# A change to a kernel

A Trainium2 kernel in raw Bass. Each change is traced through the code before it is run; then its result is given, and at the end why.

## The inputs

From the reference program:

~~~python
kernel_name = 'mk_adj_resnorm_d2_adj_r2_2b12ed'
_drawn_inputs = setup_inputs
def setup_inputs(seed: int=0):
    np.random.seed(seed)
    _w = jnp.asarray
    def _rec_inputs():
        import jax
        import jax.numpy as jnp
        _gk = jax.random.key(seed)
        x = -0.000929 + 1 * jax.random.normal(jax.random.fold_in(_gk, 1), (2048, 128), jnp.float32)
        _w = (1.0 + jnp.arange(2048, dtype=jnp.float32)) ** (-0.5)
        _w = _w / _w.mean()
        _pij = jnp.clip(0.000976562 * _w[:, None] * _w[None, :], 0.0, 1.0)
        _a = jax.random.uniform(jax.random.fold_in(_gk, 2), (2048, 2048)) < _pij
        _a = jnp.logical_or(_a, jnp.eye(2048, dtype=bool))
        _af = _a.astype(jnp.float32)
        _af = _af * jax.random.uniform(jax.random.fold_in(_gk, 3), (2048, 2048), jnp.float32, 0.05, 1)
        adj = _af
        return (x, adj)
    x, adj = _rec_inputs()
    def _L0_gnn_setup():
        import jax, jax.numpy as jnp
        import numpy as np
        N = 4096
        D = 128
        key = jax.random.key(seed)
        kx, ka, kw1, kw2 = jax.random.split(key, 4)
        x = jax.random.normal(kx, (N, D), dtype=jnp.float32)
        A = jax.random.uniform(ka, (N, N), dtype=jnp.float32)
        s = 0.05
        W1 = jax.random.normal(kw1, (D, D), dtype=jnp.float32) * s
        b1 = jnp.zeros((D,), dtype=jnp.float32)
        W2 = jax.random.normal(kw2, (D, D), dtype=jnp.float32) * s
        b2 = jnp.zeros((D,), dtype=jnp.float32)
        return {'x': x, 'A': A, 'W1': W1, 'b1': b1, 'W2': W2, 'b2': b2}
    _L0_gnn_all = _L0_gnn_setup()
    _L0_gnn_in = {k: v for k, v in _L0_gnn_all.items() if k in ('W1', 'b1', 'W2', 'b2')}
    del _L0_gnn_all
    def _L1_gnn_setup():
        import jax, jax.numpy as jnp
        import numpy as np
        N = 4096
        F_IN = 128
        FILTERS = 128
        EDGE_PROB = 0.004
        key = jax.random.key(seed)
        k_x, k_a, k_w1, k_w2, k_w3 = jax.random.split(key, 5)
        x = jax.random.normal(k_x, (N, F_IN), dtype=jnp.float32)
        A = (jax.random.uniform(k_a, (N, N)) < EDGE_PROB).astype(jnp.float32)
        scale = 1.0 / np.sqrt(F_IN)
        W1 = jax.random.normal(k_w1, (F_IN, FILTERS), dtype=jnp.float32) * scale
        W2 = jax.random.normal(k_w2, (F_IN, FILTERS), dtype=jnp.float32) * scale
        W3 = jax.random.normal(k_w3, (F_IN, FILTERS), dtype=jnp.float32) * scale
        return {'x': x, 'A': A, 'W1': W1, 'W2': W2, 'W3': W3}
    _L1_gnn_all = _L1_gnn_setup()
    _L1_gnn_in = {k: v for k, v in _L1_gnn_all.items() if k in ('W1', 'W2', 'W3')}
    del _L1_gnn_all
    return {'x': x, 'adj': adj, 'L0_gnn_W1': _L0_gnn_in['W1'], 'L0_gnn_b1': _L0_gnn_in['b1'], 'L0_gnn_W2': _L0_gnn_in['W2'], 'L0_gnn_b2': _L0_gnn_in['b2'], 'L1_gnn_W1': _L1_gnn_in['W1'], 'L1_gnn_W2': _L1_gnn_in['W2'], 'L1_gnn_W3': _L1_gnn_in['W3']}
def setup_inputs(seed=0):
    import zlib
    import numpy as np
    out = dict(_drawn_inputs(seed))
    spreads = {'L0_gnn_b1': (0.0, 0.1), 'L0_gnn_b2': (0.0, 0.1)}
    factors = {}
    for name, (base, spread) in spreads.items():
        noise = np.random.default_rng([zlib.crc32(name.encode()), seed]).standard_normal(out[name].shape)
        drawn = base * np.exp(spread * noise) if base else spread * noise
        out[name] = jnp.asarray(drawn.astype(out[name].dtype))
    for name, factor in factors.items():
        out[name] = (out[name] * factor).astype(out[name].dtype)
    return out
~~~

## The kernel

This version passes the check below. Lines that stand in the diff are not repeated here, as marked.

~~~python
from contextlib import ExitStack
import concourse.bass as bass
from concourse import mybir
P = 128
N = 2048
D = 128
TILES = N // P
CHUNK = 512
CHUNKS = N // CHUNK
TPC = CHUNK // P
# ... lines 11 to 63 stand in the diff
            at = place[0]
            size = 4
            for n in shape[1:]:
                size *= n
            place[0] += (size + 31) // 32 * 32
            return nc.alloc_sbuf_tensor_at(name, shape, dt, offset=at)
        def psum(name, shape, dt=F32):
            return ctx.enter_context(nc.psum_tensor(name, shape, dt))
# ... lines 72 to 77 stand in the diff
        ring_high = sb("ring_high", [P, RING, CHUNK], F32R)
        ring_low = sb("ring_low", [P, RING, CHUNK], F32R)
        operand_high = sb("operand_high", [P, 2, TILES, D], F32R)
        operand_low = sb("operand_low", [P, 2, TILES, D], F32R)
# ... lines 82 to 122 stand in the diff
        last_hop_groups = [slice(c * TPC, (c + 1) * TPC) for c in range(CHUNKS - 1)]
# ... lines 124 to 163 stand in the diff
        def _(pool):
            nc.gpsimd.memset(ident[:], 0.0).then_inc(ident_zero, 1)
            pool.wait_ge(ident_zero, 1)
            nc.gpsimd.affine_select(out=ident[:], in_=ident[:], compare_op=ALU.not_equal, fill=1.0, base=0,
# ... lines 168 to 282 stand in the diff
            def evacuate(hop, c):
# ... lines 284 to 451 stand in the diff
    from concourse.bass_utils import run_bass_kernel_spmd
# ... lines 453 to 462 stand in the diff
    ins = [nc.dram_tensor(name, a.shape, F32, kind="ExternalInput").ap() for name, a in arrays.items()]
    out_rows = nc.dram_tensor("out_rows", (P, TILES, D), F32, kind="ExternalOutput").ap()
    graph_layers(nc, *ins, out_rows)
    r = run_bass_kernel_spmd(nc, [arrays], core_ids=[0])
    return np.asarray(r.results[0]["out_rows"]).transpose(1, 0, 2).reshape(N, D)
~~~

## The check

Each version is built for the chip and then run in the instruction-level simulator with its race detector on. The run must end, and the outputs must be finite and agree with the reference within bounds. A version can fail by a data race, a semaphore race, a deadlock, NaN or inf, wrong values, a read of memory that it has not written, or a refusal by the build. The simulator fills memory that was never written with NaN and refuses most reads of bytes that still belong to an earlier tile. The race detector takes semaphore waits and drains, with what follows from them, as order. Queue order serves between TensorE's matmuls and transposes, except in the row-tile case below; on another engine it does not order a compute instruction's write after an earlier compute instruction's read, whatever the distance. It also counts as data races, when nothing orders them, two engines on one PSUM bank and 32-partition quadrant, reads included; two matmuls from different row tiles of one tiling mode into one bank and quadrant; and two Pool instructions in which different Q7 cores both read or both write the same 16 partitions, the cores being counted from each operand's start partition. A wait on an engine's compute instruction covers its earlier compute instructions. Most reads of SBUF or PSUM bytes last written under another tensor's name are refused, padding included.

## Change 1, to the kernel above

~~~diff
--- before.py
+++ after.py
@@ -11,53 +11,59 @@
 GROUPS = 4
 STREAMED = TILES // GROUPS - 1
 BLOCKS = GROUPS * STREAMED
-STEPS = CHUNKS * TILES
-STREAMS = CHUNKS * BLOCKS
 RING = 4
 HOPS = 5
 NORMED = (1, 4)
-WEIGHTED = (0, 2, 3, 4)
-TURNED = (1, 2, 3)
-NORM_STEPS = 4
 HALVES = 2
 EPS = 1e-5
+WIDE = TILES
+X_GROUPS = ((0, 1), (1, 4), (4, 8), (8, 12), (12, 16))
+WARM = 9
 F32 = mybir.dt.float32
 F32R = mybir.dt.float32r
 ALU = mybir.AluOpType
 ACT = mybir.ActivationFunctionType
-W1, W2, B1, B2 = 0, D, 2 * D, 2 * D + 1
-V1 = B2 + 1
-V2, V3, PARAMS = V1 + D, V1 + 2 * D, V1 + 3 * D
-def hop_order(hop):
-    if hop == 0:
-        return [(c, k) for c in range(CHUNKS) for k in range(TILES)]
+W2, B1, B2 = 0, D, D + 1
+V3 = B2 + 1
+PARAMS = V3 + D
+def tile_order(hop):
+    if hop != 2:
+        return [(hop, c, k) for c in range(CHUNKS) for k in range(TILES)]
     early = TILES - TPC
-    order = [(c, k) for c in (0, 1) for k in range(early)]
-    order += [(c, k) for c in (0, 1) for k in range(early, TILES)]
-    return order + [(c, k) for c in (2, 3) for k in range(TILES)]
-ORDER = [hop_order(hop) for hop in range(HOPS)]
-POST_AFTER = (4, 8, 4, 4)
-LIFT_AFTER, SECOND_AFTER = 3, 7
+    order = [(hop, c, k) for c in (0, 1) for k in range(early)]
+    order += [(hop, c, k) for c in (0, 1) for k in range(early, TILES)]
+    return order + [(hop, c, k) for c in (2, 3) for k in range(TILES)]
+def wide_after(hop, c):
+    return {(2, 0): 9, (2, 1): 11}.get((hop, c), 7)
+def all_steps():
+    order = [step for hop in range(HOPS) for step in tile_order(hop)]
+    after = {order.index((hop, c, TILES - 1)) + wide_after(hop, c): (hop, c, WIDE)
+             for hop in (2, 3) for c in range(CHUNKS)}
+    steps = []
+    for at, step in enumerate(order):
+        steps.append(step)
+        if at in after:
+            steps.append(after[at])
+    return steps
+STEPS = all_steps()
 def streamed(k):
     return k % (STREAMED + 1) != STREAMED
 def end_of(hop, c):
-    return hop * STEPS + ORDER[hop].index((c, TILES - 1)) + 1
+    return STEPS.index((hop, c, TILES - 1)) + 1
 def post_step(hop, c):
-    return end_of(hop, c) + (SECOND_AFTER if hop == 0 else POST_AFTER[c])
-def lift_step(c):
-    return end_of(0, c) + LIFT_AFTER
-def streams_before(step):
-    hop, at = min(step // STEPS, HOPS - 1), step
-    return hop * STREAMS + sum(streamed(k) for _, k in ORDER[hop][:at - hop * STEPS])
+    return end_of(hop, c) + (8 if (hop, c) == (2, 1) else 4)
+BEFORE = [0]
+for _, _, _k in STEPS:
+    BEFORE.append(BEFORE[-1] + streamed(_k))
+ITEMS = BEFORE[-1]
+OVERHANG = 8
 def chunk_ends(n):
     return [(hop, c) for hop in range(HOPS) for c in range(CHUNKS)
-            if (hop, c) != (HOPS - 1, CHUNKS - 1) and streams_before(end_of(hop, c)) + RING == n]
-def lifts(n):
-    return [c for c in range(CHUNKS) if streams_before(lift_step(c)) + RING == n]
+            if (hop, c) != (HOPS - 1, CHUNKS - 1) and BEFORE[end_of(hop, c)] + RING == n]
 def posts(n, later):
     return [(hop, c) for hop in range(HOPS) for c in range(CHUNKS)
-            if (hop, c) != (HOPS - 1, CHUNKS - 1) and streams_before(post_step(hop, c)) + RING + later == n]
-def graph_layers(nc: bass.Bass, a_t, x_rows, params, out_rows):
+            if (hop, c) != (HOPS - 1, CHUNKS - 1) and BEFORE[post_step(hop, c)] + RING + later == n]
+def graph_layers(nc: bass.Bass, a_t, lead_in, x_rows, params, lifts, out_rows):
     with ExitStack() as ctx:
         place = [2048]
         def sb(name, shape, dt=F32):
@@ -72,6 +78,8 @@
         def sem(name):
             return ctx.enter_context(nc.semaphore(name))
         adj = sb("adj", [P, CHUNKS, BLOCKS, CHUNK])
+        lead_blocks = range(BLOCKS - 5, BLOCKS)
+        lead = nc.alloc_sbuf_tensor_at("lead", [P, 1 + TILES, D], F32, offset=place[0] - 5 * CHUNK * 4)
         resident_high = sb("resident_high", [P, CHUNKS, GROUPS, CHUNK], F32R)
         resident_raw = nc.alloc_sbuf_tensor_at("resident_raw", [P, CHUNKS, GROUPS, CHUNK], F32, offset=place[0])
         resident_low = sb("resident_low", [P, CHUNKS, GROUPS, CHUNK], F32R)
@@ -82,41 +90,53 @@
         nodes = sb("nodes", [P, TILES, D])
         chunk_t = sb("chunk_t", [P, CHUNK])
         par = sb("par", [P, PARAMS])
+        lift_high = sb("lift_high", [P, 2, D], F32R)
+        lift_raw = nc.alloc_sbuf_tensor_at("lift_raw", [P, 2, D], F32, offset=place[0])
+        lift_low = sb("lift_low", [P, 2, D], F32R)
         ident = sb("ident", [P, P])
         stats = sb("stats", [P, TPC, 6])
         moments = sb("moments", [P, TPC, 2])
         variance = sb("variance", [P, TPC])
+        neg_mean = sb("neg_mean", [P, TPC])
         exponent = sb("exponent", [P, TPC])
         rstd = sb("rstd", [P, TPC])
-        sums = psum("sums", [P, CHUNKS, CHUNK])
-        lifted = psum("lifted", [P, CHUNK])
+        shift = sb("shift", [P, TPC])
+        filters = psum("filters", [P, CHUNKS, CHUNK])
+        pair = psum("pair", [P, 2, CHUNK])
         turned = psum("turned", [P, TPC, D])
         weighted = psum("weighted", [P, TPC, D])
         adj_in = [[sem(f"adj_in{c}_{n}") for n in range(BLOCKS)] for c in range(CHUNKS)]
         resident_in = [[sem(f"resident_in{c}_{j}") for j in range(GROUPS)] for c in range(CHUNKS)]
-        x_in = [sem(f"x_in{g}") for g in range(CHUNKS)]
+        lead_sems = [sem(f"lead_in{g}") for g in range(len(X_GROUPS))]
         layer_0_in = sem("layer_0_in")
+        x_in = sem("x_in")
+        lifts_in = sem("lifts_in")
         layer_1_in = sem("layer_1_in")
+        warm_ready = sem("warm_ready")
         ident_zero = sem("ident_zero")
         ident_ready = sem("ident_ready")
+        first_multiplied = sem("first_multiplied")
         high_ready = sem("high_ready")
         low_ready = sem("low_ready")
         high_used = sem("high_used")
         low_used = sem("low_used")
         resident_high_ready = sem("resident_high_ready")
         resident_low_ready = sem("resident_low_ready")
+        lift_high_ready = sem("lift_high_ready")
+        lift_low_ready = sem("lift_low_ready")
         chunk_summed = sem("chunk_summed")
         chunk_evacuated = sem("chunk_evacuated")
-        chunk_lifted = sem("chunk_lifted")
-        chunk_relued = sem("chunk_relued")
         post_multiplied = sem("post_multiplied")
         operand_high_ready = sem("operand_high_ready")
         operand_low_ready = sem("operand_low_ready")
-        products_added = sem("products_added")
         residual_added = sem("residual_added")
-        norm_step = sem("norm_step")
+        stats_ready = sem("stats_ready")
+        moments_ready = sem("moments_ready")
+        variance_ready = sem("variance_ready")
         exponent_ready = sem("exponent_ready")
         rstd_ready = sem("rstd_ready")
+        shift_ready = sem("shift_ready")
+        normalised = sem("normalised")
         out_stored = sem("out_stored")
         block = ctx.enter_context(nc.Block())
         half_tiles = TPC // HALVES
@@ -124,40 +144,52 @@
         last_hop_groups += [slice(t, t + half_tiles) for t in range(TILES - TPC, TILES, half_tiles)]
         last_banks = [weighted, turned]
         whole_groups = len(NORMED) * CHUNKS - 1
-        def measured(n):
-            if isinstance(n, int) and n > whole_groups:
-                return measured(n - 1) + NORM_STEPS - 1
-            return n * NORM_STEPS + 3
-        def applied(n):
-            if n < whole_groups:
-                return n * NORM_STEPS + NORM_STEPS
-            return measured(whole_groups + HALVES - 1) + n - whole_groups + 1
-        def added(hop, c):
-            return (hop - 2) * CHUNKS + c + 1
+        def sums_of(hop, c):
+            if hop in (0, 1, 4):
+                return filters[:, c, :]
+            if hop == 2:
+                return filters[:, 3, :] if c == 2 else pair[:, c % 3, :]
+            return pair[:, (c + 1) % 2, :]
+        def operands(hop, c):
+            return len(X_GROUPS) + hop * CHUNKS + c + 1
+        def residuals(hop, c):
+            return NORMED.index(hop) * CHUNKS + c + 1
+        def x_bank(g):
+            return turned if g % 2 else weighted
         @block.sync
         def _(sp):
             def load(c, k):
                 j, i = k // (STREAMED + 1), k % (STREAMED + 1)
                 if i < STREAMED:
                     n = j * STREAMED + i
+                    if c == CHUNKS - 1 and n == lead_blocks[0]:
+                        sp.wait_ge(first_multiplied, len(X_GROUPS))
                     sp.dma_start(adj[:, c, n, :], a_t[c, :, k, :]).then_inc(adj_in[c][n], 16)
                 else:
                     sp.dma_start(resident_raw[:, c, j, :], a_t[c, :, k, :]).then_inc(resident_in[c][j], 16)
-            for k in range(TILES):
-                if k % TPC == 0:
-                    g = k // TPC
-                    part = slice(g * TPC, (g + 1) * TPC)
-                    sp.dma_start(nodes[:, part, :], x_rows[:, part, :]).then_inc(x_in[g], 16)
+            def lead_part(g):
+                first, last = X_GROUPS[g]
+                part = slice(first + (g > 0), last + 1)
+                sp.dma_start(lead[:, part, :], lead_in[:, part, :]).then_inc(lead_sems[g], 16)
+            lead_part(0)
+            for k in range(1, TILES):
+                if k == 1:
+                    lead_part(1)
+                elif k % TPC == 2 and k // TPC + 2 < len(X_GROUPS):
+                    lead_part(k // TPC + 2)
+                elif k == TILES - TPC:
+                    sp.dma_start(par[:, W2:V3], params[:, W2:V3]).then_inc(layer_0_in, 16)
                 load(0, k)
-            sp.dma_start(par[:, W1:V1], params[:, W1:V1]).then_inc(layer_0_in, 16)
             for c in range(1, CHUNKS):
                 for k in range(TILES):
                     if streamed(k):
                         sp.wait_ge(adj_in[c - 1][k // (STREAMED + 1) * STREAMED + k % (STREAMED + 1)], 16)
                     load(c, k)
-            sp.dma_start(par[:, V1:], params[:, V1:]).then_inc(layer_1_in, 16)
+            sp.dma_start(nodes[:], x_rows[:]).then_inc(x_in, 16)
+            sp.dma_start(lift_raw[:], lifts[:]).then_inc(lifts_in, 16)
+            sp.dma_start(par[:, V3:], params[:, V3:]).then_inc(layer_1_in, 16)
             for n, tiles in enumerate(last_hop_groups):
-                sp.wait_ge(norm_step, applied(CHUNKS + n))
+                sp.wait_ge(normalised, CHUNKS + n + 1)
                 sp.dma_start(out_rows[:, tiles, :], nodes[:, tiles, :]).then_inc(out_stored, 16)
             sp.wait_ge(out_stored, 16 * len(last_hop_groups))
         @block.gpsimd
@@ -168,115 +200,113 @@
                                     pattern=[[-1, P]], channel_multiplier=1).then_inc(ident_ready, 1)
             nc.gpsimd.memset(exponent[:], -0.5).then_inc(exponent_ready, 1)
             pool.wait_ge(exponent_ready, 1)
-            for n in range(whole_groups):
-                pool.wait_ge(norm_step, measured(n))
-                nc.gpsimd.tensor_tensor(rstd[:], variance[:], exponent[:], ALU.pow).then_inc(rstd_ready, 1)
-            for half in range(HALVES):
-                part = slice(half * half_tiles, (half + 1) * half_tiles)
-                pool.wait_ge(norm_step, measured(whole_groups + half))
+            def root(n, part):
+                pool.wait_ge(variance_ready, n + 1)
                 nc.gpsimd.tensor_tensor(rstd[:, part], variance[:, part], exponent[:, part], ALU.pow
                                         ).then_inc(rstd_ready, 1)
+            for n in range(whole_groups):
+                if n:
+                    pool.wait_ge(normalised, n)
+                root(n, slice(0, TPC))
+                pool.wait_ge(rstd_ready, n + 1)
+                nc.gpsimd.tensor_tensor(shift[:], neg_mean[:], rstd[:], ALU.mult).then_inc(shift_ready, 1)
+            pool.wait_ge(normalised, whole_groups)
+            for half in range(HALVES):
+                root(whole_groups + half, slice(half * half_tiles, (half + 1) * half_tiles))
         @block.tensor
         def _(pe):
-            def lift(c):
-                pe.wait_ge(chunk_evacuated, c + 1)
-                if c == 0:
+            def first_products(g):
+                pe.wait_ge(lead_sems[g], 16)
+                if g >= 2:
+                    pe.wait_ge(operand_low_ready, g - 1)
+                first, last = X_GROUPS[g]
+                for t in range(first, last):
+                    done = nc.tensor.matmul(x_bank(g)[:, t - first, :], lead[:, 1 + t, :], lead[:, 0, :],
+                                            start=True, stop=True)
+                done.then_inc(first_multiplied, 1)
+            def bank_free(hop, c):
+                if hop == 0 and c == 0:
+                    pe.wait_ge(operand_low_ready, len(X_GROUPS))
+                elif hop in (0, 2, 3) and c > 0:
+                    pe.wait_ge(operand_low_ready, operands(hop, c - 1))
+                elif hop in NORMED and c > 0:
+                    pe.wait_ge(residual_added, residuals(hop, c - 1))
+                elif hop == 2:
+                    pe.wait_ge(residual_added, CHUNKS)
+            def post(hop, c):
+                pe.wait_ge(chunk_evacuated, hop * CHUNKS + c + 1)
+                if (hop, c) == (1, 0):
+                    pe.wait_ge(ident_ready, 1)
+                elif (hop, c) == (3, 0):
+                    pe.wait_ge(layer_1_in, 16)
+                elif (hop, c) == (0, 0):
                     pe.wait_ge(layer_0_in, 16)
-                else:
-                    pe.wait_ge(chunk_relued, c)
-                nc.tensor.matmul(lifted[:], par[:, W1:W1 + D], chunk_t[:], start=True, stop=True
-                                 ).then_inc(chunk_lifted, 1)
-            def weighted_free(hop, c):
-                if hop == 0 and c > 0:
-                    pe.wait_ge(operand_low_ready, CHUNKS + c)
-                elif hop == 2 and c == 0:
-                    pe.wait_ge(operand_low_ready, 2 * CHUNKS)
-                elif hop >= 2:
-                    pe.wait_ge(products_added, added(hop, c) - 1)
-            def turned_free(hop, c):
-                if hop == 1 and c > 0:
-                    pe.wait_ge(residual_added, c)
-                elif hop == 2 and c == 0:
-                    pe.wait_ge(residual_added, CHUNKS)
-                elif hop >= 2:
-                    pe.wait_ge(operand_low_ready, (hop + 1) * CHUNKS + c)
-            def post(hop, c):
-                if hop == 0:
-                    pe.wait_ge(chunk_relued, c + 1)
-                else:
-                    pe.wait_ge(chunk_evacuated, hop * CHUNKS + c + 1)
-                if hop == 1 and c == 0:
-                    pe.wait_ge(ident_ready, 1)
-                if hop == 2 and c == 0:
-                    pe.wait_ge(layer_1_in, 16)
-                if hop in WEIGHTED:
-                    weighted_free(hop, c)
-                if hop in TURNED:
-                    turned_free(hop, c)
+                bank_free(hop, c)
                 for t in range(TPC):
                     tile = chunk_t[:, t * P:(t + 1) * P]
-                    if hop in TURNED:
+                    if hop in (0, 3):
+                        w = V3 if hop else W2
+                        last = nc.tensor.matmul(weighted[:, t, :], tile, par[:, w:w + D], start=True, stop=True)
+                    else:
                         last = nc.tensor.transpose(turned[:, t, :], tile, ident[:])
-                    if hop in WEIGHTED:
-                        w = {0: W2, 2: V1, 3: V2, 4: V3}[hop]
-                        last = nc.tensor.matmul(weighted[:, t, :], tile, par[:, w:w + D], start=True, stop=True)
                 last.then_inc(post_multiplied, 1)
-            def low_product(hop, n, c, k):
+            def tile_products(hop, c, k, n):
                 j, i = k // (STREAMED + 1), k % (STREAMED + 1)
+                if k == WIDE:
+                    bank = filters[:, c, :]
+                    y_high, y_low = lift_high[:, hop - 2, :], lift_low[:, hop - 2, :]
+                    first, last = hop == 2, False
+                    if (hop, c) == (2, 0):
+                        pe.wait_ge(lift_low_ready, 1)
+                else:
+                    bank = sums_of(hop, c)
+                    y_high, y_low = operand_high[:, hop % 2, k, :], operand_low[:, hop % 2, k, :]
+                    first, last = k == 0 and hop != 4, k == TILES - 1
                 if i < STREAMED:
-                    a_low = ring_low[:, n % RING, :]
+                    a_high, a_low = ring_high[:, n % RING, :], ring_low[:, n % RING, :]
+                    pe.wait_ge(high_ready, n + 1)
+                else:
+                    a_high, a_low = resident_high[:, c, j, :], resident_low[:, c, j, :]
+                    if hop == 0:
+                        pe.wait_ge(resident_high_ready, c * GROUPS + j + 1)
+                nc.tensor.matmul(bank, y_low, a_high, start=first, stop=False)
+                used = nc.tensor.matmul(bank, y_high, a_high, start=False, stop=False)
+                if i < STREAMED:
+                    used.then_inc(high_used, 1)
                     pe.wait_ge(low_ready, n + 1)
-                else:
-                    a_low = resident_low[:, c, j, :]
-                    if hop == 0:
-                        pe.wait_ge(resident_low_ready, c * GROUPS + j + 1)
-                used = nc.tensor.matmul(sums[:, c, :], operand_high[:, hop % 2, k, :], a_low,
-                                        start=False, stop=(k == TILES - 1))
+                elif hop == 0:
+                    pe.wait_ge(resident_low_ready, c * GROUPS + j + 1)
+                used = nc.tensor.matmul(bank, y_high, a_low, start=False, stop=last)
                 if i < STREAMED:
                     used.then_inc(low_used, 1)
-                return used
-            def visits(step):
-                for c in range(CHUNKS):
-                    if lift_step(c) == step:
-                        lift(c)
-                for hop in range(HOPS):
-                    for c in range(CHUNKS):
-                        if post_step(hop, c) == step:
-                            post(hop, c)
+                if k == TILES - 1:
+                    used.then_inc(chunk_summed, 1)
+            pe.wait_ge(warm_ready, 1)
+            for _ in range(WARM):
+                nc.tensor.matmul(turned[:, 0, :], chunk_t[:, 0:P], chunk_t[:, 0:P], start=True, stop=True)
             n = 0
-            for hop in range(HOPS):
-                behind = None
-                for at, (c, k) in enumerate(ORDER[hop]):
-                    visits(hop * STEPS + at)
-                    if c == 0 and k % TPC == 0:
-                        pe.wait_ge(operand_low_ready, hop * CHUNKS + k // TPC + 1)
-                    j, i = k // (STREAMED + 1), k % (STREAMED + 1)
-                    y_high, y_low = operand_high[:, hop % 2, k, :], operand_low[:, hop % 2, k, :]
-                    if i < STREAMED:
-                        a_high = ring_high[:, n % RING, :]
-                        pe.wait_ge(high_ready, n + 1)
-                    else:
-                        a_high = resident_high[:, c, j, :]
-                        if hop == 0:
-                            pe.wait_ge(resident_high_ready, c * GROUPS + j + 1)
-                    nc.tensor.matmul(sums[:, c, :], y_high, a_high, start=(k == 0), stop=False)
-                    used = nc.tensor.matmul(sums[:, c, :], y_low, a_high, start=False, stop=False)
-                    if i < STREAMED:
-                        used.then_inc(high_used, 1)
-                    if behind is not None:
-                        low_product(hop, *behind)
-                    behind = (n, c, k)
-                    if k == TILES - 1:
-                        low_product(hop, *behind).then_inc(chunk_summed, 1)
-                        behind = None
-                    n += i < STREAMED
-            pe.wait_ge(products_added, added(HOPS - 1, CHUNKS - 1) - 1)
+            for at, (hop, c, k) in enumerate(STEPS):
+                for h in range(HOPS):
+                    for chunk in range(CHUNKS):
+                        if (h, chunk) != (HOPS - 1, CHUNKS - 1) and post_step(h, chunk) == at:
+                            post(h, chunk)
+                if hop == 0 and c == 0:
+                    for g, (first, _) in enumerate(X_GROUPS):
+                        if max(first - 2, 0) == k or (first == 1 and k == 0):
+                            first_products(g)
+                    for g, (first, _) in enumerate(X_GROUPS):
+                        if first == k:
+                            pe.wait_ge(operand_low_ready, g + 1)
+                elif c == 0 and k % TPC == 0 and k != WIDE:
+                    pe.wait_ge(operand_low_ready, operands(hop - 1, k // TPC))
+                tile_products(hop, c, k, n)
+                n += streamed(k)
+            pe.wait_ge(residual_added, residuals(HOPS - 1, CHUNKS - 2))
             for half in range(HALVES):
                 pe.wait_ge(chunk_evacuated, HOPS * CHUNKS + half)
                 for t in range(half_tiles):
                     k = half * half_tiles + t
-                    last = nc.tensor.matmul(last_banks[half][:, t, :], chunk_t[:, k * P:(k + 1) * P],
-                                            par[:, V3:V3 + D], start=True, stop=True)
+                    last = nc.tensor.transpose(last_banks[half][:, t, :], chunk_t[:, k * P:(k + 1) * P], ident[:])
                 last.then_inc(post_multiplied, 1)
         @block.scalar
         def _(act):
@@ -284,168 +314,186 @@
                 act.wait_ge(chunk_summed, hop * CHUNKS + c + 1)
                 if hop or c:
                     act.wait_ge(post_multiplied, hop * CHUNKS + c)
+                sums = sums_of(hop, c)
+                if hop < 2:
+                    if (hop, c) == (0, 0):
+                        act.wait_ge(layer_0_in, 16)
+                    b = B2 if hop else B1
+                    nc.scalar.activation(chunk_t[:], sums, ACT.Relu, bias=par[:, b:b + 1]).then_inc(chunk_evacuated, 1)
+                elif hop < 4:
+                    nc.scalar.activation(chunk_t[:], sums, ACT.Copy).then_inc(chunk_evacuated, 1)
+                else:
+                    nc.scalar.activation(chunk_t[:], sums, ACT.Copy, scale=1.0 / 3.0).then_inc(chunk_evacuated, 1)
+            def operand_tiles(hop, c):
+                part = slice(c * TPC, (c + 1) * TPC)
                 if hop == 1:
-                    nc.scalar.activation(chunk_t[:], sums[:, c, :], ACT.Relu, bias=par[:, B2:B2 + 1]
-                                         ).then_inc(chunk_evacuated, 1)
-                else:
-                    nc.scalar.activation(chunk_t[:], sums[:, c, :], ACT.Copy).then_inc(chunk_evacuated, 1)
-            def relu(c):
-                act.wait_ge(layer_0_in, 16)
-                act.wait_ge(chunk_lifted, c + 1)
-                nc.scalar.activation(chunk_t[:], lifted[:], ACT.Relu, bias=par[:, B1:B1 + 1]).then_inc(chunk_relued, 1)
-            def operand_tiles(hop, c):
-                if hop == 1:
-                    act.wait_ge(norm_step, (c + 1) * NORM_STEPS)
-                    source = nodes[:, c * TPC:(c + 1) * TPC, :]
+                    act.wait_ge(normalised, c + 1)
+                    source = nodes[:, part, :]
                 else:
                     act.wait_ge(post_multiplied, hop * CHUNKS + c + 1)
-                    source = weighted[:] if hop == 0 else turned[:]
-                nc.scalar.activation(operand_high[:, (hop + 1) % 2, c * TPC:(c + 1) * TPC, :], source, ACT.Copy
+                    source = turned[:] if hop == 2 else weighted[:]
+                nc.scalar.activation(operand_high[:, (hop + 1) % 2, part, :], source, ACT.Copy
                                      ).then_inc(operand_high_ready, 1)
             def x_tiles(g):
-                part = slice(g * TPC, (g + 1) * TPC)
-                act.wait_ge(x_in[g], 16)
-                nc.scalar.activation(operand_high[:, 0, part, :], nodes[:, part, :], ACT.Copy
+                first, last = X_GROUPS[g]
+                act.wait_ge(first_multiplied, g + 1)
+                nc.scalar.activation(operand_high[:, 0, first:last, :], x_bank(g)[:, 0:last - first, :], ACT.Copy
                                      ).then_inc(operand_high_ready, 1)
+            def norm_apply(hop, c):
+                act.wait_ge(shift_ready, residuals(hop, c))
+                for t in range(TPC):
+                    tile = nodes[:, c * TPC + t, :]
+                    last = nc.scalar.activation(tile, tile, ACT.Identity, bias=shift[:, t:t + 1],
+                                                scale=rstd[:, t:t + 1])
+                last.then_inc(normalised, 1)
             def visits(n):
                 for hop, c in chunk_ends(n):
                     evacuate(hop, c)
-                for c in lifts(n):
-                    relu(c)
                 for hop, c in posts(n, 0):
                     if hop in (0, 2, 3):
                         operand_tiles(hop, c)
+                for hop, c in posts(n, 5):
+                    if hop in NORMED:
+                        norm_apply(hop, c)
                 for hop, c in posts(n, 6):
                     if hop == 1:
                         operand_tiles(hop, c)
+            act.dma_start(adj[:, 0, 0, :], a_t[0, :, 0, :]).then_inc(adj_in[0][0], 16)
             n = 0
-            for hop in range(HOPS):
-                for c, k in ORDER[hop]:
-                    j, i = k // (STREAMED + 1), k % (STREAMED + 1)
-                    if hop == 0 and c == 0 and k % TPC == 0:
-                        x_tiles(k // TPC)
-                    if i < STREAMED:
-                        visits(n)
+            for hop, c, k in STEPS:
+                j, i = k // (STREAMED + 1), k % (STREAMED + 1)
+                if hop == 0 and c == 0:
+                    for g, (first, _) in enumerate(X_GROUPS):
+                        if max(first - 1, 0) == k:
+                            x_tiles(g)
+                if (hop, c, k) == (1, 2, 0):
+                    act.wait_ge(lifts_in, 16)
+                    nc.scalar.activation(lift_high[:], lift_raw[:], ACT.Copy).then_inc(lift_high_ready, 1)
+                if i < STREAMED:
+                    visits(n)
+                    if n >= RING:
+                        act.wait_ge(high_used, n - RING + 1)
+                        act.wait_ge(low_ready, n - RING + 1)
+                    if k == WIDE:
+                        act.wait_ge(chunk_summed, hop * CHUNKS + c + 1)
+                        source = sums_of(hop, c)
+                    else:
                         if hop == 0:
                             act.wait_ge(adj_in[c][j * STREAMED + i], 16)
-                        if n >= RING:
-                            act.wait_ge(high_used, n - RING + 1)
-                            act.wait_ge(low_ready, n - RING + 1)
-                        nc.scalar.activation(ring_high[:, n % RING, :], adj[:, c, j * STREAMED + i, :], ACT.Copy
-                                             ).then_inc(high_ready, 1)
-                        n += 1
-                    elif hop == 0:
-                        act.wait_ge(resident_in[c][j], 16)
-                        nc.scalar.activation(resident_high[:, c, j, :], resident_raw[:, c, j, :], ACT.Copy
-                                             ).then_inc(resident_high_ready, 1)
+                        source = adj[:, c, j * STREAMED + i, :]
+                    nc.scalar.activation(ring_high[:, n % RING, :], source, ACT.Copy).then_inc(high_ready, 1)
+                    n += 1
+                elif hop == 0:
+                    act.wait_ge(resident_in[c][j], 16)
+                    nc.scalar.activation(resident_high[:, c, j, :], resident_raw[:, c, j, :], ACT.Copy
+                                         ).then_inc(resident_high_ready, 1)
+            for n in range(ITEMS, ITEMS + OVERHANG):
+                visits(n)
             act.wait_ge(chunk_summed, HOPS * CHUNKS)
             act.wait_ge(post_multiplied, HOPS * CHUNKS - 1)
             for half in range(HALVES):
                 part = slice(half * half_tiles * P, (half + 1) * half_tiles * P)
-                nc.scalar.activation(chunk_t[:, part], sums[:, CHUNKS - 1, part], ACT.Copy).then_inc(chunk_evacuated, 1)
+                nc.scalar.activation(chunk_t[:, part], filters[:, CHUNKS - 1, part], ACT.Copy, scale=1.0 / 3.0
+                                     ).then_inc(chunk_evacuated, 1)
         @block.vector
         def _(dve):
-            def residual(c):
-                group = nodes[:, c * TPC:(c + 1) * TPC, :]
-                dve.wait_ge(post_multiplied, CHUNKS + c + 1)
-                nc.vector.tensor_tensor(group, turned[:], group, ALU.add).then_inc(residual_added, 1)
-            def add_products(hop, c):
+            def residual(hop, c):
                 group = nodes[:, c * TPC:(c + 1) * TPC, :]
                 dve.wait_ge(post_multiplied, hop * CHUNKS + c + 1)
-                if hop > 2:
-                    dve.wait_ge(products_added, added(hop - 1, c))
-                nc.vector.scalar_tensor_tensor(group, weighted[:], 1.0 / 3.0, group, ALU.mult, ALU.add
-                                               ).then_inc(products_added, 1)
+                if (hop, c) == (1, 0):
+                    dve.wait_ge(x_in, 16)
+                elif (hop, c) == (4, 0):
+                    dve.wait_ge(normalised, CHUNKS)
+                nc.vector.tensor_tensor(group, turned[:], group, ALU.add).then_inc(residual_added, 1)
             def norm_stats(tiles):
                 for t, tile in enumerate(tiles):
                     last = nc.vector.bn_stats(stats[:, t, :], nodes[:, tile, :])
-                last.then_inc(norm_step, 1)
-            def norm_moments(n, tiles, at=0):
-                dve.wait_ge(norm_step, measured(n) - 2)
-                for t in range(len(tiles)):
+                last.then_inc(stats_ready, 1)
+            def norm_moments(n, count, at=0):
+                dve.wait_ge(stats_ready, n + 1)
+                for t in range(count):
                     last = nc.vector.bn_aggr(moments[:, at + t, :], stats[:, t, :])
-                last.then_inc(norm_step, 1)
-                dve.wait_ge(norm_step, measured(n) - 1)
-                nc.vector.tensor_scalar(variance[:, at:at + len(tiles)], moments[:, at:at + len(tiles), 1], EPS, None,
-                                        ALU.add).then_inc(norm_step, 1)
-            def norm_apply(n, tiles, at=0):
-                dve.wait_ge(rstd_ready, n + 1)
-                for t, tile in enumerate(tiles):
-                    t += at
-                    last = nc.vector.tensor_scalar(nodes[:, tile, :], nodes[:, tile, :], moments[:, t, 0:1],
-                                                   rstd[:, t:t + 1], ALU.subtract, ALU.mult)
-                last.then_inc(norm_step, 1)
+                last.then_inc(moments_ready, 1)
+                dve.wait_ge(moments_ready, n + 1)
+                if n:
+                    dve.wait_ge(shift_ready, min(n, whole_groups))
+                part = slice(at, at + count)
+                nc.vector.tensor_scalar(neg_mean[:, part], moments[:, part, 0], -1.0, None, ALU.mult)
+                nc.vector.tensor_scalar(variance[:, part], moments[:, part, 1], EPS, None, ALU.add
+                                        ).then_inc(variance_ready, 1)
             def operand_tiles(hop, c):
                 part = slice(c * TPC, (c + 1) * TPC)
-                dve.wait_ge(operand_high_ready, (hop + 1) * CHUNKS + c + 1)
+                dve.wait_ge(operand_high_ready, operands(hop, c))
                 high, low = operand_high[:, (hop + 1) % 2, part, :], operand_low[:, (hop + 1) % 2, part, :]
-                source = {0: weighted[:], 1: nodes[:, part, :]}.get(hop, turned[:])
+                source = {1: nodes[:, part, :], 2: turned[:]}.get(hop, weighted[:])
                 nc.vector.tensor_tensor(low, source, high.bitcast(F32), ALU.subtract).then_inc(operand_low_ready, 1)
             def x_tiles(g):
-                part = slice(g * TPC, (g + 1) * TPC)
+                first, last = X_GROUPS[g]
                 dve.wait_ge(operand_high_ready, g + 1)
-                nc.vector.tensor_tensor(operand_low[:, 0, part, :], nodes[:, part, :],
-                                        operand_high[:, 0, part, :].bitcast(F32), ALU.subtract
+                nc.vector.tensor_tensor(operand_low[:, 0, first:last, :], x_bank(g)[:, 0:last - first, :],
+                                        operand_high[:, 0, first:last, :].bitcast(F32), ALU.subtract
                                         ).then_inc(operand_low_ready, 1)
-            def group_of(hop, c):
-                return NORMED.index(hop) * CHUNKS + c, range(c * TPC, (c + 1) * TPC)
             def visits(n):
                 for hop, c in posts(n, 0):
-                    if hop == 1:
-                        residual(c)
-                    elif hop == 4:
-                        add_products(hop, c)
-                for hop, c in posts(n, 4):
                     if hop in NORMED:
-                        norm_apply(*group_of(hop, c))
+                        residual(hop, c)
                 for hop, c in posts(n, 1):
                     if hop in (0, 2, 3):
                         operand_tiles(hop, c)
-                    elif hop == 1:
-                        dve.wait_ge(residual_added, c + 1)
-                        norm_stats(group_of(hop, c)[1])
                     else:
-                        dve.wait_ge(products_added, added(hop, c))
-                        norm_stats(group_of(hop, c)[1])
+                        dve.wait_ge(residual_added, residuals(hop, c))
+                        norm_stats(range(c * TPC, (c + 1) * TPC))
                 for hop, c in posts(n, 2):
-                    if hop in (2, 3):
-                        add_products(hop, c)
-                    elif hop in NORMED:
-                        norm_moments(*group_of(hop, c))
+                    if hop in NORMED:
+                        norm_moments(residuals(hop, c) - 1, TPC)
                 for hop, c in posts(n, 7):
                     if hop == 1:
                         operand_tiles(hop, c)
+            nc.vector.memset(chunk_t[:, 0:P], 0.0).then_inc(warm_ready, 1)
             n = 0
-            for hop in range(HOPS):
-                for c, k in ORDER[hop]:
-                    j, i = k // (STREAMED + 1), k % (STREAMED + 1)
-                    if hop == 0 and c == 0 and k % TPC == 0:
-                        x_tiles(k // TPC)
-                    if i < STREAMED:
-                        visits(n)
-                        if n >= RING:
-                            dve.wait_ge(low_used, n - RING + 1)
-                        dve.wait_ge(high_ready, n + 1)
-                        nc.vector.tensor_tensor(ring_low[:, n % RING, :], adj[:, c, j * STREAMED + i, :],
-                                                ring_high[:, n % RING, :].bitcast(F32), ALU.subtract
-                                                ).then_inc(low_ready, 1)
-                        n += 1
-                    elif hop == 0:
-                        dve.wait_ge(resident_high_ready, c * GROUPS + j + 1)
-                        nc.vector.tensor_tensor(resident_low[:, c, j, :], resident_raw[:, c, j, :],
-                                                resident_high[:, c, j, :].bitcast(F32), ALU.subtract
-                                                ).then_inc(resident_low_ready, 1)
+            for hop, c, k in STEPS:
+                j, i = k // (STREAMED + 1), k % (STREAMED + 1)
+                if hop == 0 and c == 0:
+                    for g, (first, _) in enumerate(X_GROUPS):
+                        if max(first - 1, 0) == k:
+                            x_tiles(g)
+                if (hop, c, k) == (1, 2, 0):
+                    dve.wait_ge(lift_high_ready, 1)
+                    nc.vector.tensor_tensor(lift_low[:], lift_raw[:], lift_high[:].bitcast(F32), ALU.subtract
+                                            ).then_inc(lift_low_ready, 1)
+                if i < STREAMED:
+                    visits(n)
+                    if n >= RING:
+                        dve.wait_ge(low_used, n - RING + 1)
+                    dve.wait_ge(high_ready, n + 1)
+                    source = sums_of(hop, c) if k == WIDE else adj[:, c, j * STREAMED + i, :]
+                    nc.vector.tensor_tensor(ring_low[:, n % RING, :], source, ring_high[:, n % RING, :].bitcast(F32),
+                                            ALU.subtract).then_inc(low_ready, 1)
+                    n += 1
+                elif hop == 0:
+                    dve.wait_ge(resident_high_ready, c * GROUPS + j + 1)
+                    nc.vector.tensor_tensor(resident_low[:, c, j, :], resident_raw[:, c, j, :],
+                                            resident_high[:, c, j, :].bitcast(F32), ALU.subtract
+                                            ).then_inc(resident_low_ready, 1)
+            for n in range(ITEMS, ITEMS + OVERHANG):
+                visits(n)
             groups = [range(t.start, t.stop) for t in last_hop_groups[-HALVES:]]
             for half, tiles in enumerate(groups):
                 part = nodes[:, tiles.start:tiles.stop, :]
                 dve.wait_ge(post_multiplied, HOPS * CHUNKS + half)
-                nc.vector.scalar_tensor_tensor(part, last_banks[half][:, 0:half_tiles, :], 1.0 / 3.0, part,
-                                               ALU.mult, ALU.add).then_inc(products_added, 1)
-                dve.wait_ge(products_added, added(HOPS - 1, CHUNKS - 1) + half)
+                nc.vector.tensor_tensor(part, last_banks[half][:, 0:half_tiles, :], part, ALU.add
+                                        ).then_inc(residual_added, 1)
+                dve.wait_ge(residual_added, residuals(HOPS - 1, CHUNKS - 1) + half)
                 norm_stats(tiles)
-                norm_moments(whole_groups + half, tiles, half * half_tiles)
+                norm_moments(whole_groups + half, half_tiles, half * half_tiles)
+            dve.wait_ge(normalised, whole_groups)
             for half, tiles in enumerate(groups):
-                norm_apply(whole_groups + half, tiles, half * half_tiles)
+                dve.wait_ge(rstd_ready, whole_groups + half + 1)
+                for t, tile in enumerate(tiles):
+                    t += half * half_tiles
+                    last = nc.vector.tensor_scalar(nodes[:, tile, :], nodes[:, tile, :], moments[:, t, 0:1],
+                                                   rstd[:, t:t + 1], ALU.subtract, ALU.mult)
+                last.then_inc(normalised, 1)
 def kernel(x, adj, L0_gnn_W1, L0_gnn_b1, L0_gnn_W2, L0_gnn_b2, L1_gnn_W1, L1_gnn_W2, L1_gnn_W3):
     import numpy as np
     import concourse.bacc as bacc
@@ -453,10 +501,11 @@
     x, adj = np.asarray(x), np.asarray(adj)
     arrays = {
         "a_t": adj.reshape(CHUNKS, CHUNK, TILES, P).transpose(0, 3, 2, 1),
+        "lead_in": np.concatenate([np.asarray(L0_gnn_W1)[:, None, :], x.T.reshape(D, TILES, P)], axis=1),
         "x_rows": x.reshape(TILES, P, D).transpose(1, 0, 2),
-        "params": np.concatenate([np.asarray(L0_gnn_W1), np.asarray(L0_gnn_W2),
-                                  np.asarray(L0_gnn_b1)[:, None], np.asarray(L0_gnn_b2)[:, None],
-                                  np.asarray(L1_gnn_W1), np.asarray(L1_gnn_W2), np.asarray(L1_gnn_W3)], axis=1),
+        "params": np.concatenate([np.asarray(L0_gnn_W2), np.asarray(L0_gnn_b1)[:, None],
+                                  np.asarray(L0_gnn_b2)[:, None], np.asarray(L1_gnn_W3)], axis=1),
+        "lifts": np.stack([np.asarray(L1_gnn_W1), np.asarray(L1_gnn_W2)], axis=1),
     }
     arrays = {name: np.ascontiguousarray(a) for name, a in arrays.items()}
     nc = bacc.Bacc("TRN2", target_bir_lowering=False, num_devices=1, dynamic_dma_scratch_size=1024)
~~~

### Trace

1. The hunks, in order.
 - Constants and schedule: one list `STEPS` with `WIDE` steps, `BEFORE`, `ITEMS`, `OVERHANG`, new `post_step`.
 - Allocation: `lead` over the end of `adj`, `lift_high`/`lift_raw`/`lift_low`, `neg_mean`, `shift`; PSUM becomes `filters` (4 banks), `pair` (2), `turned`, `weighted`; new semaphores.
 - Helpers: `sums_of`, `operands`, `residuals`, `x_bank`.
 - SP: `lead_part`, a wait before chunk 3 block 7, later `nodes` and `lift_raw` loads.
 - Pool: `root`, then `shift = neg_mean * rstd`.
 - PE: warm matmuls, `first_products`, a new product order, wide products, final transposes.
 - ACT: wide sources, `norm_apply`, overhang. DVE: residuals, statistics, `lift_low`, final halves.
 - Host: `lead_in`, `params`, `lifts`.

2. Space in bytes per partition. 2048 + adj 98304 = 100352. Two resident tensors of 32768 give 165888. Rings 16384 give 182272. Operands 32768 give 215040. Nodes 8192 and chunk_t 2048 give 225280. `par` is 258*4 = 1032, padded 1056: 226336. Lifts 2048: 228384. ident 512, stats 96, moments 32, five 32-byte vectors 160: 229184. The Trainium skill gives 224 KiB = 229376 active, so 192 bytes remain; the scratch is set to 1024 and placement starts at 2048. PSUM uses 4+2+1+1 = 8 banks, exactly all. Semaphores are about 100 of the 256 on the core, of which some are reserved.

3. Does `lead` survive its aliasing? Its size is 17*512 = 8704 bytes, starting 10240 before the end of `adj`, which is chunk 3 block 7. SP loads block 7 only after `sp.wait_ge(first_multiplied, len(X_GROUPS))`, and blocks 8 to 11 are issued later. `lead` is read only by `first_products`, all five of which are then done. Parts: g0 slice(0,2), g1 (2,5), g2 (5,9), g3 (9,13), g4 (13,17); they tile 0..16, and each group's semaphore is waited. Closed.

4. `lift_raw` uses `place[0]` after `lift_high`, so it covers `lift_low`, not `lift_high`. ACT reads raw after `lifts_in`; DVE waits `lift_high_ready` and reads raw while writing low at the same elements. No later raw read exists. PE waits `lift_low_ready` at (2,0,WIDE).

5. Start-up. DVE memsets `chunk_t[:, 0:P]`, and PE waits `warm_ready`, so the warm matmuls read written zeros. `first_products` runs for g0, g1 at k=0, then g2, g3, g4 at k=2, 6, 10. ACT and DVE take them at k=0, 0, 3, 7, 11. At k=2 PE waits `operand_low_ready` 1, which needs only g0. At k=6 it waits 2, at k=10 it waits 3, so each bank is free after both readers. ACT at k=7 waits for count 4, which PE gives at k=6 from items already emitted. No cycle.

6. The ring. PE increments `high_used` on the second matmul, after both uses of `a_high`, and `low_used` on the third. ACT item n waits `high_used` and `low_ready` at n-3; DVE waits `low_used` n-3. k=15 is resident (15%4 = 3), so its last matmul carries only `chunk_summed`. `WIDE` is 16, 16%4 = 0, hence streamed and counted in `BEFORE`.

7. Wide positions, with hop 2 starting at step 0. Tiles (2,0,15) and (2,1,15) are order 27 and 31. Wides follow order 36, 42, 54 and 70; hop 3's follow 86, 102, 118 and 134. Wide (2,0) is step 37. With B28 items before step 28, its number is B28+7. Evacuation (2,0) is at B28+4. At B28+7 ACT first evacuates (2,1) and copies `turned` of (2,0), then emits the wide. Could that deadlock? Evacuation (2,1) waits `post_multiplied` 9, from post(2,0) at step 32, which needs items below B28+3 and evacuation (2,0). Both are earlier. Post(2,1) is delayed to step 40 and waits for operand low (2,0), done by DVE at B28+8, whose preceding wide needs only finished sums. Closed.

8. Bank reuse. Hop 2 uses pair0, pair1, filters3, pair0; hop 3 uses pair1, pair0, pair1, pair0. (2,3) starts at order 48, after wide (2,0) at 36: PE has waited `high_ready` and `low_ready` of that item, so both readers are done, and post(2,0) covered the evacuation. (3,0) at 64 follows wide (2,1) at 42; (3,1) at 80 follows wide (2,3) at 70; (3,2) at 96 follows 86; (3,3) at 112 follows 102. Filters3, holding sum (2,2), is overwritten by wide (2,3) at 70, after wide (2,2) at 54. ACT and DVE never read one bank together here: DVE waits for the wide's `high_ready`, behind ACT's evacuation.

9. Accumulation. The first wide in each filters bank is hop 2's with `start=True`. Hop 3 wides and all hop 4 products use False (`k == 0 and hop != 4`). The skill's PSUM page says the first matmul clears the bank's bits and the rest add. No other start hits filters0..2 afterwards, and filters3 receives its wide start after its sum was read. The bank ends as V1ᵀz1ᵀ + V2ᵀz2ᵀ + (A z2 V3)ᵀ, then scale 1/3, transpose and residual. Algebraically this is the former sum. `x.T.reshape(D, TILES, P)` with W1 gives xW1, matching the lift before hop 0.

10. `turned` and `weighted`. post(0,0) waits low count 5; post(1,c) waits `residual_added` c; post(2,0) waits 4; post(3,0) has no bank wait, but weighted was last read for operand (0,3), count 9, awaited at (1,0,12). post(4,0) follows operand (2,3), awaited at (3,0,12). The final turned half waits residual 7.

11. Norm chain for group m. DVE statistics, moments and variance increment in turn; the next `bn_stats` follows the moments wait, and the next `bn_aggr` waits stats, covering the earlier moments reads. Overwriting `neg_mean` and `variance` waits `shift_ready` m. Pool overwrites `rstd` after `normalised` m, so ACT and its own mult are done. ACT waits `shift_ready` m+1. Could the chain stall the ring? With post at B, DVE works at B+4, +5, +6 and ACT applies at B+9; no earlier PE step needs it. Hop 1's c=3 operand is low at relative item 14, and (2,0,12) sits behind 18 items.

12. The end. post(4,2) has B = ITEMS-9, so `norm_apply` falls at n = ITEMS, inside the overhang. Final evacuations wait 20 sums and 19 posts; evacuated counts are 20, 21. DVE waits post 20, 21 and residual 8, 9. Pool roots 8 and 9 write disjoint halves. DVE waits `normalised` 7 before adding 8 and 9, so ACT's and DVE's increments are ordered; SP waits 5..9.

13. Nodes. x_in is waited at residual (1,0). Residual (4,0) waits `normalised` 4, and PE's waits on operand low cover DVE's own earlier reads before the hop 4 writes.

14. The riskiest new access is wide (2,3) with start=True on filters3, closed by `pe.wait_ge(low_ready, n + 1)` for wide (2,2). The narrow SBUF margin of 192 bytes is the next concern. No fault was found, so a pass is forecast.

Verdict before the run: it passes the check (chance of passing: 86 in 100).

### Result

The version passed the check. It also gave the right result on a Trainium2 chip.

## Why change 1 passed

A near version failed with a data race:

~~~text
RaceCondition: Single-core race (core 0)
WRITE(ident_64) without proper synchronization with prior op READ(ident_64) which is PE instruction #9, but this WRITE is only synchronized with PE instructions through #0.
Prior Instruction I-254 :  PE Matmult out=[dt.float32@turned_set:[[512, 128], [1, 128]]] in=[dt.float32@ident_64_set:[[128, 128], [1, 128]], dt.float32@ident_64_set:[[128, 128], [1, 128]]] start_tensor_calc=True stop_tensor_calc=True tile_size=(128, 128) tile_position=(0, 0) 
[cut]
~~~

From that version to this one:

~~~diff
--- before.py
+++ after.py
@@ -113,4 +113,5 @@
         lifts_in = sem("lifts_in")
         layer_1_in = sem("layer_1_in")
+        warm_ready = sem("warm_ready")
         ident_zero = sem("ident_zero")
         ident_ready = sem("ident_ready")
@@ -235,6 +236,10 @@
             def post(hop, c):
                 pe.wait_ge(chunk_evacuated, hop * CHUNKS + c + 1)
-                if (hop, c) == (3, 0):
+                if (hop, c) == (1, 0):
+                    pe.wait_ge(ident_ready, 1)
+                elif (hop, c) == (3, 0):
                     pe.wait_ge(layer_1_in, 16)
+                elif (hop, c) == (0, 0):
+                    pe.wait_ge(layer_0_in, 16)
                 bank_free(hop, c)
                 for t in range(TPC):
@@ -277,7 +282,7 @@
                 if k == TILES - 1:
                     used.then_inc(chunk_summed, 1)
-            pe.wait_ge(ident_zero, 1)
+            pe.wait_ge(warm_ready, 1)
             for _ in range(WARM):
-                nc.tensor.matmul(turned[:, 0, :], ident[:], ident[:], start=True, stop=True)
+                nc.tensor.matmul(turned[:, 0, :], chunk_t[:, 0:P], chunk_t[:, 0:P], start=True, stop=True)
             n = 0
             for at, (hop, c, k) in enumerate(STEPS):
@@ -445,4 +450,5 @@
                     if hop == 1:
                         operand_tiles(hop, c)
+            nc.vector.memset(chunk_t[:, 0:P], 0.0).then_inc(warm_ready, 1)
             n = 0
             for hop, c, k in STEPS:
~~~

The place that could break most easily is the operand of the warm matmuls. In the near version PE waits `ident_zero` and reads `ident`. Pool also waits only `ident_zero` before its `affine_select` overwrites `ident`, so nothing makes that write wait for PE.

The message names I-254, a matmul into `turned` with both inputs from `ident`, as the earlier read. The later write is the `affine_select`: the only other write to `ident` is the memset, which finishes before PE passes `ident_zero`. The message says that it is synchronised with PE only through #0.

This version takes `chunk_t[:, 0:P]` instead. DVE zeroes it and increments `warm_ready`, and `pe.wait_ge(warm_ready, 1)` orders the reads after the write. The next writer is ACT's evacuation of (0, 0), behind `act.wait_ge(chunk_summed, hop * CHUNKS + c + 1)`. PE gives that count only after the 9 warm matmuls, and by the check's rule a wait on an engine's compute instruction covers its earlier compute instructions. The warm output in `turned` is overwritten by the g = 1 lead products of the same PE queue.

The rule that another engine's overwrite must wait for the reader's completion comes from the message and the check's text.

The trace in hindsight. Step 5 comes nearest to the deciding place: it shows that the warm matmuls "read written zeros", but it does not close the later overwrite of `chunk_t` by ACT, which `chunk_summed` orders. That overwrite is the hazard the near version had on `ident`. Recounted and right: 229184 bytes used with 192 left (step 2), wide steps after order 36, 42, 54 and 70 (step 7), relative item 14 against 18 items (step 11), and B = ITEMS-9 (step 12). The pass settles the doubt over the 192-byte margin, and on the chip the result was right too. No step rests on left-out lines.

To carry over. When warm-up matmuls borrow a buffer as a dummy operand, check both that its bytes are written before the read and that the next writer on another engine waits for the completion of those matmuls, as here through a PE increment on a later matmul.
